# Loop semaphores given a starting count by the GpSimd setup code, with their waits raised by the same amount

A Trainium2 kernel in raw Bass, reviewed for correctness before it was run.

## The reference

~~~python
import numpy as np
import jax
import jax.numpy as jnp
def _softmax(x, axis=-1):
    return jax.nn.softmax(x, axis=axis)
def _gelu(x):
    return jax.nn.gelu(x, approximate=True)
def _silu(x):
    return jax.nn.silu(x)
def _sigmoid(x):
    return jax.nn.sigmoid(x)
def _layernorm(x, axis=-1, eps=1e-05):
    m = jnp.mean(x, axis=axis, keepdims=True)
    v = jnp.var(x, axis=axis, keepdims=True)
    return (x - m) / jnp.sqrt(v + eps)
def _scatter_add(tgt, idx, src, axis=0):
    return tgt.at[idx].add(src)
def _segment_sum(src, seg, n):
    return jax.ops.segment_sum(src, seg, n)
kernel_name = 'mk_prb_d1_jaxref_r4_551a56'
def setup_inputs(seed: int=0):
    np.random.seed(seed)
    _w = jnp.asarray
    def _L0_attn_setup():
        import jax, jax.numpy as jnp
        import numpy as np
        EPS = 1e-06
        CAP = 15.0
        NH = 8
        def soft_cap(x, cap=CAP):
            return cap * jnp.tanh(x / cap)
        def _mlstm_scan(q, k, v, i_pre, f_pre):
            B, S, nh, DQ = q.shape
            DV = v.shape[-1]
            scale = DQ ** (-0.5)
            def step(carry, xs):
                C, n, m = carry
                q_t, k_t, v_t, i_t, f_t = xs
                f_log = jax.nn.log_sigmoid(f_t)
                m_new = jnp.maximum(f_log + m, i_t)
                F = jnp.exp(f_log + m - m_new)
                I = jnp.exp(i_t - m_new)
                C_new = F[..., None, None] * C + (I[..., None] * k_t)[..., :, None] * v_t[..., None, :]
                n_new = F[..., None] * n + I[..., None] * k_t
                qs = q_t * scale
                h_num = jnp.einsum('bhd,bhdv->bhv', qs, C_new)
                qn = jnp.einsum('bhd,bhd->bh', qs, n_new)
                denom = jnp.maximum(jnp.abs(qn), jnp.exp(-m_new)) + EPS
                h = h_num / denom[..., None]
                return ((C_new, n_new, m_new), h)
            C0 = jnp.zeros((B, nh, DQ, DV), q.dtype)
            n0 = jnp.zeros((B, nh, DQ), q.dtype)
            m0 = jnp.zeros((B, nh), q.dtype)
            to_s = lambda a: jnp.moveaxis(a, 1, 0)
            (Cf, nf, mf), hs = jax.lax.scan(step, (C0, n0, m0), (to_s(q), to_s(k), to_s(v), to_s(i_pre), to_s(f_pre)))
            return (jnp.moveaxis(hs, 0, 1), (Cf, nf, mf))
        def _multihead_norm(h, gamma):
            h32 = h.astype(jnp.float32)
            mu = jnp.mean(h32, axis=-1, keepdims=True)
            var = jnp.mean((h32 - mu) ** 2, axis=-1, keepdims=True)
            hn = (h32 - mu) * jax.lax.rsqrt(var + EPS)
            return (hn * gamma).astype(h.dtype)
        def _reference_tuple_inner(x, Wq, Wk, Wv, Wog, Wig, big, Wfg, bfg, gamma, Wout):
            B, S, D = x.shape
            q = x @ Wq.T
            k = x @ Wk.T
            v = x @ Wv.T
            o_preact = x @ Wog.T
            i_pre = soft_cap(x @ Wig.T + big)
            f_pre = soft_cap(x @ Wfg.T + bfg)
            q = q.reshape(B, S, NH, -1)
            k = k.reshape(B, S, NH, -1)
            v = v.reshape(B, S, NH, -1)
            h, state = _mlstm_scan(q, k, v, i_pre, f_pre)
            h_norm = _multihead_norm(h, gamma).reshape(B, S, -1)
            h_out = jax.nn.sigmoid(o_preact) * h_norm
            y = h_out @ Wout.T
            return (y, *state)
        key = jax.random.key(seed)
        ks = jax.random.split(key, 12)
        B, S, D = (2, 512, 512)
        QK, V = (D // 2, D)
        DHV = V // NH
        s = lambda fan_in: 1.0 / np.sqrt(fan_in)
        return {'x': jax.random.normal(ks[0], (B, S, D), jnp.float32), 'Wq': jax.random.normal(ks[1], (QK, D), jnp.float32) * s(D), 'Wk': jax.random.normal(ks[2], (QK, D), jnp.float32) * s(D), 'Wv': jax.random.normal(ks[3], (V, D), jnp.float32) * s(D), 'Wog': jax.random.normal(ks[4], (V, D), jnp.float32) * s(D), 'Wig': jax.random.normal(ks[5], (NH, D), jnp.float32) * s(D), 'big': jax.random.normal(ks[6], (NH,), jnp.float32) * 0.1, 'Wfg': jax.random.normal(ks[7], (NH, D), jnp.float32) * s(D), 'bfg': jax.random.normal(ks[8], (NH,), jnp.float32) * 0.1 + 3.0, 'gamma': jnp.ones((NH, DHV), jnp.float32), 'Wout': jax.random.normal(ks[9], (D, V), jnp.float32) * s(V)}
    _L0_attn_in = _L0_attn_setup()
    def _L0_ffn_setup():
        import jax, jax.numpy as jnp
        import numpy as np
        DIM_IN = 512
        DIM_HIDDEN = 2048
        key = jax.random.key(seed)
        k_x, k_g, k_u, k_d = jax.random.split(key, 4)
        s_in = 1.0 / np.sqrt(DIM_IN)
        s_hid = 1.0 / np.sqrt(DIM_HIDDEN)
        x = jax.random.normal(k_x, (4, 512, DIM_IN), dtype=jnp.float32)
        w_gate = jax.random.uniform(k_g, (DIM_HIDDEN, DIM_IN), jnp.float32, -s_in, s_in)
        w_up = jax.random.uniform(k_u, (DIM_HIDDEN, DIM_IN), jnp.float32, -s_in, s_in)
        w_down = jax.random.uniform(k_d, (DIM_IN, DIM_HIDDEN), jnp.float32, -s_hid, s_hid)
        return {'x': x, 'w_gate': w_gate, 'w_up': w_up, 'w_down': w_down}
    _L0_ffn_in = _L0_ffn_setup()
    _d = {'L0_attn_x': _L0_attn_in['x'], 'L0_attn_Wq': _L0_attn_in['Wq'], 'L0_attn_Wk': _L0_attn_in['Wk'], 'L0_attn_Wv': _L0_attn_in['Wv'], 'L0_attn_Wog': _L0_attn_in['Wog'], 'L0_attn_Wig': _L0_attn_in['Wig'], 'L0_attn_big': _L0_attn_in['big'], 'L0_attn_Wfg': _L0_attn_in['Wfg'], 'L0_attn_bfg': _L0_attn_in['bfg'], 'L0_attn_gamma': _L0_attn_in['gamma'], 'L0_attn_Wout': _L0_attn_in['Wout'], 'L0_ffn_w_gate': _L0_ffn_in['w_gate'], 'L0_ffn_w_up': _L0_ffn_in['w_up'], 'L0_ffn_w_down': _L0_ffn_in['w_down']}
    _x0 = _d['L0_attn_x']
    _d['L0_attn_x'] = jax.random.normal(jax.random.fold_in(jax.random.key(seed), 1), (8, 1024, 512), dtype=_x0.dtype)
    del _x0
    return _d
def reference(L0_attn_x, L0_attn_Wq, L0_attn_Wk, L0_attn_Wv, L0_attn_Wog, L0_attn_Wig, L0_attn_big, L0_attn_Wfg, L0_attn_bfg, L0_attn_gamma, L0_attn_Wout, L0_ffn_w_gate, L0_ffn_w_up, L0_ffn_w_down):
    def _L0_attn_ref(x, Wq, Wk, Wv, Wog, Wig, big, Wfg, bfg, gamma, Wout):
        import jax, jax.numpy as jnp
        import numpy as np
        EPS = 1e-06
        CAP = 15.0
        NH = 8
        def soft_cap(x, cap=CAP):
            return cap * jnp.tanh(x / cap)
        def _mlstm_scan(q, k, v, i_pre, f_pre):
            B, S, nh, DQ = q.shape
            DV = v.shape[-1]
            scale = DQ ** (-0.5)
            def step(carry, xs):
                C, n, m = carry
                q_t, k_t, v_t, i_t, f_t = xs
                f_log = jax.nn.log_sigmoid(f_t)
                m_new = jnp.maximum(f_log + m, i_t)
                F = jnp.exp(f_log + m - m_new)
                I = jnp.exp(i_t - m_new)
                C_new = F[..., None, None] * C + (I[..., None] * k_t)[..., :, None] * v_t[..., None, :]
                n_new = F[..., None] * n + I[..., None] * k_t
                qs = q_t * scale
                h_num = jnp.einsum('bhd,bhdv->bhv', qs, C_new)
                qn = jnp.einsum('bhd,bhd->bh', qs, n_new)
                denom = jnp.maximum(jnp.abs(qn), jnp.exp(-m_new)) + EPS
                h = h_num / denom[..., None]
                return ((C_new, n_new, m_new), h)
            C0 = jnp.zeros((B, nh, DQ, DV), q.dtype)
            n0 = jnp.zeros((B, nh, DQ), q.dtype)
            m0 = jnp.zeros((B, nh), q.dtype)
            to_s = lambda a: jnp.moveaxis(a, 1, 0)
            (Cf, nf, mf), hs = jax.lax.scan(step, (C0, n0, m0), (to_s(q), to_s(k), to_s(v), to_s(i_pre), to_s(f_pre)))
            return (jnp.moveaxis(hs, 0, 1), (Cf, nf, mf))
        def _multihead_norm(h, gamma):
            h32 = h.astype(jnp.float32)
            mu = jnp.mean(h32, axis=-1, keepdims=True)
            var = jnp.mean((h32 - mu) ** 2, axis=-1, keepdims=True)
            hn = (h32 - mu) * jax.lax.rsqrt(var + EPS)
            return (hn * gamma).astype(h.dtype)
        def _reference_tuple_inner(x, Wq, Wk, Wv, Wog, Wig, big, Wfg, bfg, gamma, Wout):
            B, S, D = x.shape
            q = x @ Wq.T
            k = x @ Wk.T
            v = x @ Wv.T
            o_preact = x @ Wog.T
            i_pre = soft_cap(x @ Wig.T + big)
            f_pre = soft_cap(x @ Wfg.T + bfg)
            q = q.reshape(B, S, NH, -1)
            k = k.reshape(B, S, NH, -1)
            v = v.reshape(B, S, NH, -1)
            h, state = _mlstm_scan(q, k, v, i_pre, f_pre)
            h_norm = _multihead_norm(h, gamma).reshape(B, S, -1)
            h_out = jax.nn.sigmoid(o_preact) * h_norm
            y = h_out @ Wout.T
            return (y, *state)
        return _reference_tuple_inner(x, Wq, Wk, Wv, Wog, Wig, big, Wfg, bfg, gamma, Wout)[0]
    def _L0_ffn_ref(x, w_gate, w_up, w_down):
        import jax, jax.numpy as jnp
        import numpy as np
        DIM_IN = 512
        DIM_HIDDEN = 2048
        gate = jnp.einsum('bsd,hd->bsh', x, w_gate)
        up = jnp.einsum('bsd,hd->bsh', x, w_up)
        gated = jax.nn.silu(gate) * up
        return jnp.einsum('bsh,dh->bsd', gated, w_down)
    x = L0_attn_x
    xn = _layernorm(x, axis=-1)
    x = x + _L0_attn_ref(xn, L0_attn_Wq, L0_attn_Wk, L0_attn_Wv, L0_attn_Wog, L0_attn_Wig, L0_attn_big, L0_attn_Wfg, L0_attn_bfg, L0_attn_gamma, L0_attn_Wout) + _L0_ffn_ref(xn, L0_ffn_w_gate, L0_ffn_w_up, L0_ffn_w_down)
    return x
_drawn_inputs = setup_inputs
def setup_inputs(seed=0):
    import zlib
    import numpy as np
    out = dict(_drawn_inputs(seed))
    spreads = {'L0_attn_gamma': (1.0, 0.2)}
    factors = {'L0_attn_big': 64.0}
    for name, (base, spread) in spreads.items():
        noise = np.random.default_rng([zlib.crc32(name.encode()), seed]).standard_normal(out[name].shape)
        drawn = base * np.exp(spread * noise) if base else spread * noise
        out[name] = jnp.asarray(drawn.astype(out[name].dtype))
    for name, factor in factors.items():
        out[name] = (out[name] * factor).astype(out[name].dtype)
    return out
~~~

## The kernel before

This version passed the check below.

Parts that the change does not touch are left out, as marked.

~~~python
from contextlib import ExitStack
import concourse.bass as bass
from concourse import mybir
ALU = mybir.AluOpType
ACT = mybir.ActivationFunctionType
AX = mybir.AxisListType
F32 = mybir.dt.float32
F32R = mybir.dt.float32r
F16 = mybir.dt.float16
BF16 = mybir.dt.bfloat16
I32 = mybir.dt.int32
R_MAX = bass.bass_isa.ReduceOp.max
P = 128
D = 512
KC = D // P
BATCH, SEQ = 8, 1024
BLOCK = 256
NCH = BLOCK // P
NB = BATCH * SEQ // BLOCK
PER_SEQ = SEQ // BLOCK
NH, DQ, DV = 8, 32, 64
NG = 2
HG = NH // NG
VW = DV + 2
GW = HG * VW
HID = 2048
NJ = HID // P
GR = 40
NU = 2 * NH * DQ
XS = 2.0 ** 8
WS = 2.0 ** 14
HS = 2.0 ** -50
OS = 2.0 ** 10
MASKED = -30000.0
CAP = 15.0
LN_EPS, EPS = 1e-5, 1e-6
USES = (["gates", "q", "k", "v0", "v1", "ffn0", "ffn1", "ffn2", "ffn3", "wT", "wbc", "ffn4", "kT", "ffn5", "o0",
         "ffn6", "st0", "ffn7", "ffn8", "st1", "ffn9", "ffn10", "st2", "ffn11", "hoT0", "ffn12", "st3", "o1",
         "ffn13", "att0", "ffn14", "ffn15", "xT0", "xT1", "hoT1", "att1"])
NUSE = len(USES)
assert NUSE % 3 == 0
TELLS = [n for n in USES if not n.startswith("xT")]
def bank_no(name):
    return USES.index(name) % 3
def uses_told(b, before=NUSE):
    return sum(n in TELLS for n in USES[b:before:3])
AFTER = {j: [] for j in range(NJ)}
AFTER[2] = ["stats"]
AFTER[3] = ["wT", "wbc"]
AFTER[4] = ["kT", "es0"]
AFTER[5] = ["o0", "mean_var"]
AFTER[6] = ["es1", "pv0"]
AFTER[7] = ["xn"]
AFTER[8] = ["es2", "pv1", "center0"]
AFTER[9] = ["scale0"]
AFTER[10] = ["heads0", "es3", "pv2"]
AFTER[11] = ["hoT0"]
AFTER[12] = ["pv3", "o1", "center1"]
AFTER[13] = ["att0", "scale1"]
AFTER[14] = ["heads1"]
AFTER[15] = ["xT0", "xT1", "hoT1"]
WCOLS = {"gates": KC * GR, "qk": KC * NU, "v": KC * D, "o": KC * D, "g": KC * HID, "u": KC * HID, "d": NJ * D,
         "out": KC * D}
WNAMES = list(WCOLS)
HALF = 8192
ROUNDS = [(1, ["gates", "qk", "v", "o"]), (0, ["g"]), (1, ["u"]), (0, ["d"]), (1, ["out"])]
NS = len(WNAMES)
U_ROUND = 2
DVE_OWN = 55
class Count:
    def __init__(self, sem, per):
        self.sem, self.per, self.k = sem, per, 0
    def step(self, ins):
        self.k += 1
        ins.then_inc(self.sem, 1)
    def settle(self, eng, i):
        eng.wait_ge(self.sem, i * self.per + self.k)
    def close(self):
        assert self.k == self.per, (self.k, self.per)
def mlstm_mlp_kernel(nc, x, w_dram, gate_bias, gamma, out):
    ctx = ExitStack()
    with ctx:
        def sb(name, shape, dt):
            return ctx.enter_context(nc.sbuf_tensor(name, shape, dt))
        def pb(name):
            return ctx.enter_context(nc.psum_tensor(name, [P, 512], F32))
        def sem(name):
            return ctx.enter_context(nc.semaphore(name))
        wt = {n: sb(f"parts_{n}", [P, 2, c], F16) for n, c in WCOLS.items()}
        w_gates = wt["gates"][:, :, :].rearrange("p h (k f) -> p h k f", k=KC)
        w_qk = wt["qk"][:, :, :].rearrange("p h (k f) -> p h k f", k=KC)
# ... lines 92 to 94 left out
        w_u = wt["u"][:, :, :].rearrange("p h (k f) -> p h k f", k=KC)
        w_d = wt["d"][:, :, :].rearrange("p h (j f) -> p h j f", j=NJ)
        w_out = wt["out"][:, :, :].rearrange("p h (k f) -> p h k f", k=KC)
        ident = sb("ident", [P, P], F32)
        ident_b = sb("ident_b", [P, P], BF16)
        mask = sb("mask", [P, HG, P], BF16)
        spread = sb("spread", [P, NG, P], F32)
        diag = sb("diag", [P, NH], F32)
        own_head = sb("own_head", [P, GW], F32)
        restart = sb("restart", [NH, BLOCK], F32)
        keep = sb("keep", [P, NB + 1], F32)
        amax = sb("amax", [P, NS], F32)
        amax_all = sb("amax_all", [P, NS], F32)
        pow2 = sb("pow2", [P, NS], F32)
        wscale = sb("wscale", [P, NS], F32)
        unscale = sb("unscale", [P, NS + 2], F32)
        bias = sb("bias", [GR, 1], F32)
        gam = sb("gam", [P, KC], F32)
        half_pow = sb("half_pow", [P, NH], F32)
        ln_eps = sb("ln_eps", [P, NCH], F32)
        xs = sb("xs", [P, NCH], F32)
        minus_xs = sb("minus_xs", [P, NCH], F32)
        sc = {n: i for i, n in enumerate(WNAMES)}
        xt = sb("xt", [P, KC, 2, BLOCK], F16)
        pair_r = sb("pair_r", [P, NH, P], F32R)
        pair_l = sb("pair_l", [P, BLOCK], F32R)
        sizes = [("qs", 512), ("qi", 512), ("qb", 2048), ("kf", 512), ("kt", 512), ("v", NCH * NH * VW), ("to", 512),
                 ("pm", 1024), ("tg", 256), ("lf", 256), ("ip", 256), ("bc", 256), ("mm", 256), ("uu", 256),
                 ("aa", 256), ("wr", 256), ("uhl", 256), ("state", NG * GW), ("upd", GW), ("num", NH * VW),
                 ("sq", 512), ("hof", 512), ("hoh", 512), ("tt", 512), ("hh", 768), ("res", 1024), ("wtok", NCH * 72),
                 ("small", 160)]
        first_x = max(sum(n for _, n in sizes), 2 * HALF - 2048)
        cols = first_x + 2048
        arena = sb("arena", [P, cols], F32)
        at, off = {}, 0
        for name, n in sizes:
            at[name] = arena[:, off:off + n]
            off += n
        stage = [arena[:, 0:HALF], arena[:, HALF:2 * HALF]]
# ... lines 134 to 155 left out
        HB = 3
# ... lines 157 to 182 left out
        x_loaded = sem("x_loaded")
        out_stored = sem("out_stored")
        res_copied = sem("res_copied")
        res_done = sem("res_done")
        work_full = sem("work_full")
        work_free = [sem(f"work_free{n}") for n in range(3)]
        stats_ready = sem("stats_ready")
        factors_ready = sem("factors_ready")
# ... lines 191 to 199 left out
        s_full = sem("s_full")
        exp_done = sem("exp_done")
        p_ready = sem("p_ready")
        qb_ready = sem("qb_ready")
        qi_ready = sem("qi_ready")
        pv_full = sem("pv_full")
        num_ready = sem("num_ready")
        state_ready = sem("state_ready")
        centered = sem("centered")
        squared = sem("squared")
        var_ready = sem("var_ready")
        rd_ready = sem("rd_ready")
        ho_ready = sem("ho_ready")
        ho_hi = sem("ho_hi")
        tanh_done = sem("tanh_done")
        h_hi = sem("h_hi")
        h_ready = sem("h_ready")
        acc_full = sem("acc_full")
        acc_free = sem("acc_free")
        act_own = sem("act_own")
        dve_own = sem("dve_own")
        pool_own = sem("pool_own")
        def bank(name):
            return work[bank_no(name)]
        def free_of(name):
            return work_free[bank_no(name)]
        def wait_bank(eng, i, name):
            n, b = USES.index(name), bank_no(name)
            eng.wait_ge(work_free[b], i * uses_told(b) + uses_told(b, n))
            if n >= 3 and USES[n - 3].startswith("xT"):
                eng.wait_ge(xt_ready, NCH * (i + 1) + int(USES[n - 3][-1]) + 1)
        def wait_full(eng, i, name):
            eng.wait_ge(work_full, i * NUSE + USES.index(name) + 1)
        def wait_drained(eng, i, name):
            b = bank_no(name)
            eng.wait_ge(work_free[b], i * uses_told(b) + uses_told(b, USES.index(name)) + 1)
        block = ctx.enter_context(nc.Block())
        x_blocks = x.rearrange("(i c p) d -> i p c d", c=NCH, p=P)
        out_blocks = out.rearrange("(i c p) d -> i p c d", c=NCH, p=P)
        @block.sync
        def _(sp):
            sp.dma_start(bias[:, :], gate_bias).then_inc(small_loaded, 16)
            sp.dma_start(gam[:, :], gamma).then_inc(small_loaded, 16)
            for r, (half, names) in enumerate(ROUNDS):
                if r >= 2:
                    sp.wait_ge(w_split, sum(len(n) for _, n in ROUNDS[:r - 1]))
                o = 0
                for n in names:
                    sp.dma_start(stage[half][:, o:o + WCOLS[n]], w_dram[n]).then_inc(w_loaded[r], 16)
                    o += WCOLS[n]
            sp.wait_ge(w_split, sum(len(n) for _, n in ROUNDS[:U_ROUND + 1]))
            sp.dma_start(xin, x_blocks[0, :, :, :]).then_inc(x_loaded, 16)
            with sp.Fori(0, NB) as i:
                sp.wait_ge(res_copied, NCH * (i + 1))
                sp.dma_start(xin, x_blocks[bass.ds((i + 1) % NB, 1), :, :, :]).then_inc(x_loaded, 16)
                sp.wait_ge(res_done, NCH * (i + 1))
                sp.dma_start(out_blocks[bass.ds(i, 1), :, :, :], res).then_inc(out_stored, 16)
            sp.wait_ge(x_loaded, 16 * (NB + 1))
            sp.wait_ge(out_stored, 16 * NB)
        @block.gpsimd
        def _(pool):
            g = nc.gpsimd
            own_k = [0]
            def link(ins):
                own_k[0] += 1
                ins.then_inc(pool_set, 1)
                pool.wait_ge(pool_set, own_k[0])
            link(g.memset(ident[:, :], 0.0))
            link(g.affine_select(out=ident[:, :], in_=ident[:, :], compare_op=ALU.not_equal, fill=1.0, base=0,
                                 pattern=[[-1, P]], channel_multiplier=1))
            link(g.tensor_copy(ident_b[:, :], ident[:, :]))
            link(g.memset(mask[:, :, :], 0.0))
            link(g.affine_select(out=mask[:, :, :], in_=mask[:, :, :], compare_op=ALU.is_ge, fill=MASKED, base=0,
                                 pattern=[[0, HG], [1, P]], channel_multiplier=-1))
            link(g.memset(spread[:, :, :], 0.0))
            spread4 = spread[:, :, :].rearrange("p g (h d) -> p g h d", h=HG)
            link(g.affine_select(out=spread4, in_=spread4, compare_op=ALU.not_equal, fill=1.0, base=0,
                                 pattern=[[-HG, NG], [-1, HG], [0, DQ]], channel_multiplier=1))
# ... lines 278 to 294 left out
            link(g.memset(keep[:, :], 1.0))
            link(g.memset(keep[:, 0:NB + 1:PER_SEQ], 0.0))
            link(g.memset(ln_eps[:, :], LN_EPS))
            link(g.memset(xs[:, :], XS))
            link(g.memset(minus_xs[:, :], -XS))
            g.memset(half_pow[:, :], -0.5).then_inc(consts, 1)
            done = 0
            for _, names in ROUNDS:
                a, b = sc[names[0]], sc[names[-1]] + 1
                done += len(names)
                pool.wait_ge(w_max, done)
                g.partition_all_reduce(amax_all[:, a:b], amax[:, a:b], P, R_MAX).then_inc(w_max_all, 1)
            pool.wait_ge(w_split, NS)
            link(g.memset(wr, 0.0))
            link(g.memset(tg, 0.0))
            link(g.memset(uhl.bitcast(F32), 0.0))
            link(g.memset(at["state"], 0.0))
            link(g.memset(at["qb"], 0.0))
            link(g.memset(v[:, :, :, DV:DV + 1], 1.0))
            link(g.memset(v[:, :, :, DV + 1:VW], 0.0))
            g.memset(small, 0.0).then_inc(ready_set, 1)
            pool.wait_ge(ready_set, 1)
            def norm_factors(i, own):
                own.step(g.tensor_tensor(rstd, mean_var[:, :, 1], ln_eps[:, :], ALU.add))
                own.settle(pool, i)
                own.step(g.tensor_tensor(rstd, rstd, half_pow[:, 0:NCH], ALU.pow))
                own.settle(pool, i)
                own.step(g.tensor_tensor(shift, rstd, minus_xs[:, :], ALU.mult))
                own.settle(pool, i)
                own.step(g.tensor_tensor(rstd, rstd, xs[:, :], ALU.mult))
                g.tensor_tensor(shift, shift, mean_var[:, :, 0], ALU.mult).then_inc(factors_ready, 1)
            pool.wait_ge(stats_ready, 2)
            first = Count(pool_set, 0)
            first.k = own_k[0]
            norm_factors(0, first)
            with pool.Fori(0, NB) as i:
                own = Count(pool_own, 4)
                def pair(c):
                    g.tensor_tensor(pair_r[0:GR, :, :],
                                    uhl[0:GR, c * P:(c + 1) * P].bitcast(F32).unsqueeze(1).broadcast_to((GR, NH, P)),
# ... lines 335 to 354 left out
        def _(act):
            s = nc.scalar
            n = 0
            for r, (half, names) in enumerate(ROUNDS):
                o = 0
                for name in names:
                    n += 1
                    act.wait_ge(w_scaled, r + 1)
                    s.activation(wt[name][:, 0, :], stage[half][:, o:o + WCOLS[name]], ACT.Copy,
                                 scale=wscale[:, sc[name]:sc[name] + 1]).then_inc(w_hi, 1)
# ... lines 365 to 368 left out
            def norm_x(i):
                act.wait_ge(factors_ready, i + 1)
                for c in range(NCH):
                    s.activation(xn[:, c, :], xin[:, c, :], ACT.Identity, bias=shift[:, c:c + 1],
                                 scale=rstd[:, c:c + 1]).then_inc(xn_ready, 1)
            act.wait_ge(w_unscaled, 1)
            act.wait_ge(ready_set, 1)
            norm_x(0)
            for c in range(NCH):
                act.wait_ge(first_xt, c + 1)
                x_high(0, c, (e_bank, s_bank)[c][:, :])
            with act.Fori(0, NB) as i:
                own = Count(act_own, 1)
                wait_full(act, i, "gates")
                s.activation(tg[0:GR, :], bank("gates")[0:GR, 0:BLOCK], ACT.Tanh, bias=bias[:, 0:1],
                             scale=unscale[0:GR, 0:1]).then_inc(free_of("gates"), 1)
                wait_drained(act, i, "gates")
                own.step(s.activation(lf[0:NH, :], tg[32:32 + NH, :], ACT.Exp, scale=-CAP))
                own.settle(act, i)
                s.activation(lf[0:NH, :], lf[0:NH, :], ACT.Ln, bias=1.0).then_inc(log_f_ready, 1)
                wait_full(act, i, "q")
                s.activation(at["qs"], bank("q")[:, :], ACT.Copy,
                             scale=unscale[:, NS:NS + 1]).then_inc(free_of("q"), 1)
                wait_full(act, i, "k")
                s.activation(at["kf"], bank("k")[:, :], ACT.Copy,
                             scale=unscale[:, sc["qk"]:sc["qk"] + 1]).then_inc(free_of("k"), 1)
                for c in range(NCH):
                    wait_full(act, i, f"v{c}")
                    s.activation(v[:, c, :, 0:DV], bank(f"v{c}")[:, :].rearrange("p (h e) -> p h e", h=NH), ACT.Copy,
                                 scale=unscale[:, sc["v"]:sc["v"] + 1]).then_inc(free_of(f"v{c}"), 1)
                act.wait_ge(out_stored, 16 * i)
                act.wait_ge(x_loaded, 16 * (i + 1))
                for c in range(NCH):
                    s.activation(res[:, c, :], xin[:, c, :], ACT.Copy).then_inc(res_copied, 1)
                for j in range(NJ):
                    wait_full(act, i, f"ffn{j}")
                    if j >= 2:
                        act.wait_ge(h_ready, i * NJ + j - 1)
                    s.activation(tt[:, j % 2, :], bank(f"ffn{j}")[:, 0:BLOCK], ACT.Tanh,
                                 scale=unscale[:, sc["g"]:sc["g"] + 1]).then_inc(tanh_done, 1)
                    wait_drained(act, i, f"ffn{j}")
                    s.activation(hh[:, j % HB, 0, :], tt[:, j % 2, :], ACT.Copy).then_inc(h_hi, 1)
                    if j == 2:
                        act.wait_ge(rows_ready, i + 1)
                        s.activation(we[0:72, :], wr[0:72, :], ACT.Exp).then_inc(we_ready, 1)
                    for step in AFTER[j]:
                        k = int(step[-1]) if step[-1].isdigit() else 0
                        if step == "wT":
                            wait_full(act, i, "wT")
                            s.activation(at["wtok"], bank("wT")[:, 0:NCH * 72], ACT.Copy).then_inc(free_of("wT"), 1)
                        elif step.startswith("es"):
                            act.wait_ge(e_full, i * 4 + k + 1)
                            if k >= 2:
                                act.wait_ge(pv_full, i * 4 + k - 1)
                            s.activation(pm[:, k % 2, :], e_bank[:, :], ACT.Exp).then_inc(exp_done, 1)
                        elif step in ("o0", "o1"):
                            wait_full(act, i, step)
                            act.wait_ge(ho_ready, i * NCH + k)
                            s.activation(to, bank(step)[:, :], ACT.Tanh,
                                         scale=unscale[:, sc["o"]:sc["o"] + 1]).then_inc(free_of(step), 1)
                        elif step.startswith("pv"):
                            act.wait_ge(pv_full, i * 4 + k + 1)
                            act.wait_ge(ho_ready, i * NCH + k // 2)
                            s.activation(num[:, HG * (k % 2):HG * (k % 2) + HG, :],
                                         o_bank[:, 0:GW].rearrange("p (h e) -> p h e", h=HG),
                                         ACT.Copy).then_inc(num_ready, 1)
                        elif step.startswith("center"):
                            act.wait_ge(centered, i * NCH + k + 1)
                            s.activation(sq, num[:, :, 0:DV], ACT.Square).then_inc(squared, 1)
                        elif step.startswith("hoT"):
                            wait_full(act, i, step)
                            s.activation(ho[:, 0, :, :], bank(step)[:, :].rearrange("p (k t) -> p k t", k=KC),
                                         ACT.Copy).then_inc(ho_hi, 1)
                        elif step == "xn":
                            act.wait_ge(xt_ready, NCH * (i + 1))
                            norm_x(i + 1)
                        elif step.startswith("xT"):
                            wait_full(act, i, step)
                            x_high(i, k, bank(step)[:, :])
                own.close()
        @block.vector
        def _(dve):
# ... lines 451 to 533 left out
            with dve.Fori(0, NB) as i:
# ... lines 535 to 545 left out
                for c in range(NCH):
                    span, end = slice(c * P, (c + 1) * P), c * P + P - 1
                    prev = m_carry if c == 0 else mm[0:NH, c * P - 1:c * P]
                    own.step(d.tensor_scalar(wr[0:NH, span], uu[0:NH, span], prev, -1.0, ALU.subtract, ALU.mult))
                    own.step(d.tensor_scalar(wr[32:32 + NH, span], aa[0:NH, span], uu[0:NH, end:end + 1], None,
# ... lines 551 to 565 left out
                for j in range(NJ):
# ... lines 567 to 574 left out
                    for step in AFTER[j]:
                        k_ = int(step[-1]) if step[-1].isdigit() else 0
                        if step == "stats":
                            dve.wait_ge(x_loaded, 16 * (i + 2))
                            stats(own)
                        elif step == "mean_var":
                            means()
                        elif step == "wbc":
                            wb = bank("wbc")[:, :].rearrange("p (g t) -> p g t", g=NG)
                            wait_full(dve, i, "wbc")
                            wait_drained(dve, i, "q")
                            d.tensor_tensor(at["qi"], at["qs"], bank("wbc")[:, :], ALU.mult).then_inc(qi_ready, 1)
                            d.tensor_copy(decay, wb[:, :, P - 1:BLOCK:P]).then_inc(free_of("wbc"), 1)
                        elif step == "kT":
                            wait_full(dve, i, "kT")
                            wait_drained(dve, i, "wT")
                            d.tensor_tensor(kt[:, :, :].rearrange("p c (h e) -> p c h e", h=NH),
                                            bank("kT")[:, :].rearrange("p (c h e) -> p c h e", c=NCH, h=NH),
                                            wtok[:, :, 32:32 + NH].unsqueeze(3).broadcast_to((P, NCH, NH, DQ)),
                                            ALU.mult).then_inc(free_of("kT"), 1)
                        elif step.startswith("es"):
                            dve.wait_ge(exp_done, i * 4 + k_ + 1)
                            dve.wait_ge(s_full, i * 4 + k_ + 1)
                            d.tensor_tensor(pm[:, k_ % 2, :], pm[:, k_ % 2, :], s_bank[:, :],
                                            ALU.mult).then_inc(p_ready, 1)
                        elif step.startswith("pv"):
                            c, g = k_ // 2, k_ % 2
                            wait_full(dve, i, f"st{k_}")
                            wait_drained(dve, i, "wbc")
                            d.tensor_tensor(upd, own_head[:, :], bank(f"st{k_}")[:, 0:GW],
                                            ALU.mult).then_inc(free_of(f"st{k_}"), 1)
                            wait_drained(dve, i, f"st{k_}")
                            d.scalar_tensor_tensor(out=state[:, g, :], in0=state[:, g, :],
                                                   scalar=decay[:, g, c:c + 1], in1=upd, op0=ALU.mult,
                                                   op1=ALU.add).then_inc(state_ready, 1)
                            if k_ == 3:
                                dve.wait_ge(state_ready, i * 5 + 4)
                                d.tensor_scalar(at["state"], at["state"], keep[:, bass.ds(i + 1, 1)], None,
                                                ALU.mult).then_inc(state_ready, 1)
                        elif step.startswith("center"):
                            dve.wait_ge(num_ready, i * 4 + 2 * k_ + 2)
                            own.step(d.tensor_reduce(hsum, num[:, :, 0:DV], AX.X, ALU.add))
                            own.settle(dve, i)
                            own.step(d.tensor_scalar(mu, hsum, 1.0 / DV, None, ALU.mult))
                            own.settle(dve, i)
                            d.tensor_tensor(num[:, :, 0:DV], num[:, :, 0:DV],
                                            mu.unsqueeze(2).broadcast_to((P, NH, DV)),
                                            ALU.subtract).then_inc(centered, 1)
                            own.step(d.scalar_tensor_tensor(out=den, in0=num[:, :, DV], scalar=-1.0,
                                                            in1=wtok[:, k_, 64:64 + NH], op0=ALU.mult, op1=ALU.max))
                            own.settle(dve, i)
                            own.step(d.tensor_tensor(den, den, num[:, :, DV], ALU.max))
                            own.settle(dve, i)
                            own.step(d.tensor_scalar(den, den, EPS, None, ALU.add))
                            own.settle(dve, i)
                            own.step(d.reciprocal(rden, den))
                        elif step.startswith("scale"):
                            dve.wait_ge(squared, i * NCH + k_ + 1)
                            own.step(d.tensor_reduce(vsum, sq, AX.X, ALU.add))
                            own.settle(dve, i)
# ... lines 635 to 639 left out
                        elif step.startswith("heads"):
                            dve.wait_ge(rd_ready, i * NCH + k_ + 1)
                            own.step(d.scalar_tensor_tensor(out=fac, in0=rden, scalar=OS, in1=rd, op0=ALU.mult,
                                                            op1=ALU.mult))
# ... lines 644 to 646 left out
                            own.settle(dve, i)
                            wait_drained(dve, i, f"o{k_}")
                            d.scalar_tensor_tensor(out=hof.rearrange("p (h e) -> p h e", h=NH),
                                                   in0=to.rearrange("p (h e) -> p h e", h=NH), scalar=1.0,
                                                   in1=num[:, :, 0:DV], op0=ALU.add,
                                                   op1=ALU.mult).then_inc(ho_ready, 1)
                        elif step.startswith("hoT"):
                            dve.wait_ge(ho_hi, i * NCH + k_ + 1)
                            d.tensor_tensor(ho[:, 1, :, :], bank(step)[:, :].rearrange("p (k t) -> p k t", k=KC),
                                            ho[:, 0, :, :], ALU.subtract).then_inc(free_of(step), 1)
                        elif step.startswith("xT"):
                            x_low(i + 1, k_, bank(step)[:, :])
                        elif step == "att0":
                            add_mlstm(i, 0)
                add_mlstm(i, 1)
                for c in range(NCH):
                    dve.wait_ge(acc_full, i * NCH + c + 1)
                    wait_drained(dve, i, f"att{c}")
                    d.scalar_tensor_tensor(out=res[:, c, :], in0=acc[c][:, :], scalar=unscale[:, NS + 1:NS + 2],
                                           in1=res[:, c, :], op0=ALU.mult, op1=ALU.add).then_inc(res_done, 1)
                own.close()
        @block.tensor
        def _(pe):
# ... lines 670 to 678 left out
                return mm_
            def by_token(dst, c, w):
                span = slice(c * P, (c + 1) * P)
                for k in range(KC):
                    mm_ = three(dst, (xt[:, k, 0, span], xt[:, k, 1, span]), (w[:, 0, k, :], w[:, 1, k, :]),
                                k == 0, k == KC - 1)
                return mm_
            pe.wait_ge(consts, 1)
            for c in range(NCH):
                pe.wait_ge(xn_ready, c + 1)
                for k in range(KC):
                    tr = t.transpose((e_bank, s_bank)[c][:, k * P:(k + 1) * P], xn[:, c, k * P:(k + 1) * P],
                                     ident[:, :])
                tr.then_inc(first_xt, 1)
            with pe.Fori(0, NB) as i:
                def down(j):
                    pe.wait_ge(h_ready, i * NJ + j + 1)
                    for c in range(NCH):
                        if j == 0:
                            pe.wait_ge(res_done, i * NCH)
                        span = slice(c * P, (c + 1) * P)
                        h = hh[:, j % HB, :, :]
                        mm_ = three(acc[c][:, :], (h[:, 0, span], h[:, 1, span]), (w_d[:, 0, j, :], w_d[:, 1, j, :]),
                                    j == 0, j == NJ - 1)
                        if j == NJ - 1:
                            mm_.then_inc(acc_full, 1)
                def project(c):
                    wait_drained(pe, i, f"hoT{c}")
                    for n in range(KC):
                        mm_ = three(bank(f"att{c}")[:, :], (ho[:, 0, n, :], ho[:, 1, n, :]),
                                    (w_out[:, 0, n, :], w_out[:, 1, n, :]), n == 0, n == KC - 1)
                    mm_.then_inc(work_full, 1)
                pe.wait_ge(xt_ready, NCH * (i + 1))
                wait_bank(pe, i, "gates")
                by_feature(bank("gates")[0:GR, 0:BLOCK], w_gates, 0, GR).then_inc(work_full, 1)
                for name, f in (("q", 0), ("k", NH * DQ)):
                    wait_bank(pe, i, name)
                    for g in range(NG):
                        mm_ = by_feature(bank(name)[:, g * BLOCK:(g + 1) * BLOCK], w_qk, f + g * P, f + (g + 1) * P)
                    mm_.then_inc(work_full, 1)
                for c in range(NCH):
                    wait_bank(pe, i, f"v{c}")
                    by_token(bank(f"v{c}")[:, :], c, w_v).then_inc(work_full, 1)
                for j in range(NJ):
                    name = f"ffn{j}"
                    wait_bank(pe, i, name)
                    by_feature(bank(name)[:, 0:BLOCK], w_g, j * P, (j + 1) * P)
                    by_feature(bank(name)[:, BLOCK:2 * BLOCK], w_u, j * P, (j + 1) * P).then_inc(work_full, 1)
                    if j >= 2:
                        down(j - 2)
                    for step in AFTER[j]:
                        k = int(step[-1]) if step[-1].isdigit() else 0
                        if step in USES:
                            wait_bank(pe, i, step)
                        if step == "wT":
                            pe.wait_ge(we_ready, i + 1)
                            for c in range(NCH):
                                tr = t.transpose(bank(step)[:, c * 72:(c + 1) * 72], we[0:72, c * P:(c + 1) * P],
                                                 ident[0:72, 0:72])
                            tr.then_inc(work_full, 1)
                        elif step == "wbc":
                            for g in range(NG):
                                mm_ = t.matmul(bank(step)[:, g * BLOCK:(g + 1) * BLOCK], spread[0:72, g, :],
                                               we[0:72, :], start=True, stop=True)
                            mm_.then_inc(work_full, 1)
                        elif step == "kT":
                            wait_drained(pe, i, "k")
                            for c in range(NCH):
                                for g in range(NG):
                                    n = c * NG + g
                                    tr = t.transpose(bank(step)[:, n * P:(n + 1) * P], kf[:, g, c * P:(c + 1) * P],
                                                     ident[:, :])
                            tr.then_inc(work_full, 1)
                        elif step.startswith("es"):
                            c, g = k // 2, k % 2
                            span = slice(c * P, (c + 1) * P)
                            pe.wait_ge(pair_ready, i * NCH + c + 1)
                            pe.wait_ge(exp_done, i * 4 + k)
                            t.matmul(e_bank[:, :], ident_b[:, :], mask[:, :, :], start=True, stop=False)
                            t.matmul(e_bank[:, :], pair_l[:, span], pair_r[:, g * HG:(g + 1) * HG, :], start=False,
                                     stop=True).then_inc(e_full, 1)
                            pe.wait_ge(qb_ready, (i + 1) * HG)
                            pe.wait_ge(p_ready, i * 4 + k)
                            t.matmul(s_bank[:, :], kf[:, g, span], qb[:, g, :, span], start=True,
                                     stop=True).then_inc(s_full, 1)
                        elif step in ("o0", "o1"):
                            by_token(bank(step)[:, :], k, w_o).then_inc(work_full, 1)
                        elif step.startswith("pv"):
                            c, g = k // 2, k % 2
                            span = slice(c * P, (c + 1) * P)
                            pe.wait_ge(qi_ready, i + 1)
                            pe.wait_ge(state_ready, i * 5 + (k - 1 if c else 0))
                            pe.wait_ge(num_ready, i * 4 + k)
                            t.matmul(o_bank[:, 0:GW], qi[:, g, span], state[:, g, :], start=True, stop=False,
                                     skip_group_check=True)
                            wait_drained(pe, i, f"v{c}")
                            pe.wait_ge(p_ready, i * 4 + k + 1)
                            for h in range(HG):
                                mm_ = t.matmul(o_bank[:, h * VW:(h + 1) * VW], pm[:, k % 2, h * P:(h + 1) * P],
                                               v[:, c, g * HG + h, :], start=False, stop=(h == HG - 1),
                                               skip_group_check=True)
                            mm_.then_inc(pv_full, 1)
                            wait_bank(pe, i, f"st{k}")
                            wait_drained(pe, i, "kT")
                            t.matmul(bank(f"st{k}")[:, 0:GW], kt[:, c, g * P:(g + 1) * P],
                                     v[:, c, g * HG:(g + 1) * HG, :], start=True,
                                     stop=True).then_inc(work_full, 1)
                        elif step.startswith("hoT"):
                            pe.wait_ge(ho_ready, i * NCH + k + 1)
                            for n in range(KC):
                                tr = t.transpose(bank(step)[:, n * P:(n + 1) * P], hof[:, n * P:(n + 1) * P],
                                                 ident[:, :])
                            tr.then_inc(work_full, 1)
                        elif step == "att0":
                            project(0)
                        elif step.startswith("xT"):
                            pe.wait_ge(xn_ready, NCH * (i + 1) + k + 1)
                            for n in range(KC):
                                tr = t.transpose(bank(step)[:, n * P:(n + 1) * P], xn[:, k, n * P:(n + 1) * P],
                                                 ident[:, :])
                            tr.then_inc(work_full, 1)
                down(NJ - 2)
                down(NJ - 1)
                wait_bank(pe, i, "att1")
                project(1)
def kernel(L0_attn_x, L0_attn_Wq, L0_attn_Wk, L0_attn_Wv, L0_attn_Wog, L0_attn_Wig, L0_attn_big, L0_attn_Wfg,
           L0_attn_bfg, L0_attn_gamma, L0_attn_Wout, L0_ffn_w_gate, L0_ffn_w_up, L0_ffn_w_down):
    import numpy as np
# ... lines 807 to 825 left out
    ap = {n: nc.dram_tensor(f"{n}_dram", a.shape, F32, kind="ExternalInput").ap() for n, a in arrays.items()}
    out = nc.dram_tensor("out_dram", (BATCH * SEQ, D), F32, kind="ExternalOutput").ap()
# ... lines 828 to 831 left out
~~~

## The change

Several semaphores say that a buffer or bank is free, so their first-trip waits were for a count of zero and were met by nothing. The change introduces `START = 1` and has GpSimd raise ten of these semaphores once, after the arena has been cleared, by small memsets of a scratch column `begun`. Every wait on them is raised by `START`. The first trip is then released by a real increment ordered after setup, and later trips keep their relative counts.

~~~diff
--- before.py
+++ after.py
@@ -65,8 +65,9 @@
 HALF = 8192
 ROUNDS = [(1, ["gates", "qk", "v", "o"]), (0, ["g"]), (1, ["u"]), (0, ["d"]), (1, ["out"])]
 NS = len(WNAMES)
 U_ROUND = 2
+START = 1
 DVE_OWN = 55
 class Count:
     def __init__(self, sem, per):
         self.sem, self.per, self.k = sem, per, 0
@@ -110,8 +111,9 @@
         unscale = sb("unscale", [P, NS + 2], F32)
         bias = sb("bias", [GR, 1], F32)
         gam = sb("gam", [P, KC], F32)
         half_pow = sb("half_pow", [P, NH], F32)
+        begun = sb("begun", [P, 1], F32)
         ln_eps = sb("ln_eps", [P, NCH], F32)
         xs = sb("xs", [P, NCH], F32)
         minus_xs = sb("minus_xs", [P, NCH], F32)
         sc = {n: i for i, n in enumerate(WNAMES)}
@@ -224,16 +226,16 @@
         def free_of(name):
             return work_free[bank_no(name)]
         def wait_bank(eng, i, name):
             n, b = USES.index(name), bank_no(name)
-            eng.wait_ge(work_free[b], i * uses_told(b) + uses_told(b, n))
+            eng.wait_ge(work_free[b], START + i * uses_told(b) + uses_told(b, n))
             if n >= 3 and USES[n - 3].startswith("xT"):
                 eng.wait_ge(xt_ready, NCH * (i + 1) + int(USES[n - 3][-1]) + 1)
         def wait_full(eng, i, name):
             eng.wait_ge(work_full, i * NUSE + USES.index(name) + 1)
         def wait_drained(eng, i, name):
             b = bank_no(name)
-            eng.wait_ge(work_free[b], i * uses_told(b) + uses_told(b, USES.index(name)) + 1)
+            eng.wait_ge(work_free[b], START + i * uses_told(b) + uses_told(b, USES.index(name)) + 1)
         block = ctx.enter_context(nc.Block())
         x_blocks = x.rearrange("(i c p) d -> i p c d", c=NCH, p=P)
         out_blocks = out.rearrange("(i c p) d -> i p c d", c=NCH, p=P)
         @block.sync
@@ -251,12 +253,12 @@
             sp.dma_start(xin, x_blocks[0, :, :, :]).then_inc(x_loaded, 16)
             with sp.Fori(0, NB) as i:
                 sp.wait_ge(res_copied, NCH * (i + 1))
                 sp.dma_start(xin, x_blocks[bass.ds((i + 1) % NB, 1), :, :, :]).then_inc(x_loaded, 16)
-                sp.wait_ge(res_done, NCH * (i + 1))
+                sp.wait_ge(res_done, START + NCH * (i + 1))
                 sp.dma_start(out_blocks[bass.ds(i, 1), :, :, :], res).then_inc(out_stored, 16)
             sp.wait_ge(x_loaded, 16 * (NB + 1))
-            sp.wait_ge(out_stored, 16 * NB)
+            sp.wait_ge(out_stored, START + 16 * NB)
         @block.gpsimd
         def _(pool):
             g = nc.gpsimd
             own_k = [0]
@@ -311,8 +313,10 @@
             link(g.memset(at["state"], 0.0))
             link(g.memset(at["qb"], 0.0))
             link(g.memset(v[:, :, :, DV:DV + 1], 1.0))
             link(g.memset(v[:, :, :, DV + 1:VW], 0.0))
+            for started in (*work_free, out_stored, res_done, exp_done, p_ready, num_ready, ho_ready, state_ready):
+                g.memset(begun[:, :], 0.0).then_inc(started, START)
             g.memset(small, 0.0).then_inc(ready_set, 1)
             pool.wait_ge(ready_set, 1)
             def norm_factors(i, own):
                 own.step(g.tensor_tensor(rstd, mean_var[:, :, 1], ln_eps[:, :], ALU.add))
@@ -395,9 +399,9 @@
                 for c in range(NCH):
                     wait_full(act, i, f"v{c}")
                     s.activation(v[:, c, :, 0:DV], bank(f"v{c}")[:, :].rearrange("p (h e) -> p h e", h=NH), ACT.Copy,
                                  scale=unscale[:, sc["v"]:sc["v"] + 1]).then_inc(free_of(f"v{c}"), 1)
-                act.wait_ge(out_stored, 16 * i)
+                act.wait_ge(out_stored, START + 16 * i)
                 act.wait_ge(x_loaded, 16 * (i + 1))
                 for c in range(NCH):
                     s.activation(res[:, c, :], xin[:, c, :], ACT.Copy).then_inc(res_copied, 1)
                 for j in range(NJ):
@@ -422,14 +426,14 @@
                                 act.wait_ge(pv_full, i * 4 + k - 1)
                             s.activation(pm[:, k % 2, :], e_bank[:, :], ACT.Exp).then_inc(exp_done, 1)
                         elif step in ("o0", "o1"):
                             wait_full(act, i, step)
-                            act.wait_ge(ho_ready, i * NCH + k)
+                            act.wait_ge(ho_ready, START + i * NCH + k)
                             s.activation(to, bank(step)[:, :], ACT.Tanh,
                                          scale=unscale[:, sc["o"]:sc["o"] + 1]).then_inc(free_of(step), 1)
                         elif step.startswith("pv"):
                             act.wait_ge(pv_full, i * 4 + k + 1)
-                            act.wait_ge(ho_ready, i * NCH + k // 2)
+                            act.wait_ge(ho_ready, START + i * NCH + k // 2)
                             s.activation(num[:, HG * (k % 2):HG * (k % 2) + HG, :],
                                          o_bank[:, 0:GW].rearrange("p (h e) -> p h e", h=HG),
                                          ACT.Copy).then_inc(num_ready, 1)
                         elif step.startswith("center"):
@@ -592,9 +596,9 @@
                                             bank("kT")[:, :].rearrange("p (c h e) -> p c h e", c=NCH, h=NH),
                                             wtok[:, :, 32:32 + NH].unsqueeze(3).broadcast_to((P, NCH, NH, DQ)),
                                             ALU.mult).then_inc(free_of("kT"), 1)
                         elif step.startswith("es"):
-                            dve.wait_ge(exp_done, i * 4 + k_ + 1)
+                            dve.wait_ge(exp_done, START + i * 4 + k_ + 1)
                             dve.wait_ge(s_full, i * 4 + k_ + 1)
                             d.tensor_tensor(pm[:, k_ % 2, :], pm[:, k_ % 2, :], s_bank[:, :],
                                             ALU.mult).then_inc(p_ready, 1)
                         elif step.startswith("pv"):
@@ -607,13 +611,13 @@
                             d.scalar_tensor_tensor(out=state[:, g, :], in0=state[:, g, :],
                                                    scalar=decay[:, g, c:c + 1], in1=upd, op0=ALU.mult,
                                                    op1=ALU.add).then_inc(state_ready, 1)
                             if k_ == 3:
-                                dve.wait_ge(state_ready, i * 5 + 4)
+                                dve.wait_ge(state_ready, START + i * 5 + 4)
                                 d.tensor_scalar(at["state"], at["state"], keep[:, bass.ds(i + 1, 1)], None,
                                                 ALU.mult).then_inc(state_ready, 1)
                         elif step.startswith("center"):
-                            dve.wait_ge(num_ready, i * 4 + 2 * k_ + 2)
+                            dve.wait_ge(num_ready, START + i * 4 + 2 * k_ + 2)
                             own.step(d.tensor_reduce(hsum, num[:, :, 0:DV], AX.X, ALU.add))
                             own.settle(dve, i)
                             own.step(d.tensor_scalar(mu, hsum, 1.0 / DV, None, ALU.mult))
                             own.settle(dve, i)
@@ -694,9 +698,9 @@
                 def down(j):
                     pe.wait_ge(h_ready, i * NJ + j + 1)
                     for c in range(NCH):
                         if j == 0:
-                            pe.wait_ge(res_done, i * NCH)
+                            pe.wait_ge(res_done, START + i * NCH)
                         span = slice(c * P, (c + 1) * P)
                         h = hh[:, j % HB, :, :]
                         mm_ = three(acc[c][:, :], (h[:, 0, span], h[:, 1, span]), (w_d[:, 0, j, :], w_d[:, 1, j, :]),
                                     j == 0, j == NJ - 1)
@@ -752,28 +756,28 @@
                         elif step.startswith("es"):
                             c, g = k // 2, k % 2
                             span = slice(c * P, (c + 1) * P)
                             pe.wait_ge(pair_ready, i * NCH + c + 1)
-                            pe.wait_ge(exp_done, i * 4 + k)
+                            pe.wait_ge(exp_done, START + i * 4 + k)
                             t.matmul(e_bank[:, :], ident_b[:, :], mask[:, :, :], start=True, stop=False)
                             t.matmul(e_bank[:, :], pair_l[:, span], pair_r[:, g * HG:(g + 1) * HG, :], start=False,
                                      stop=True).then_inc(e_full, 1)
                             pe.wait_ge(qb_ready, (i + 1) * HG)
-                            pe.wait_ge(p_ready, i * 4 + k)
+                            pe.wait_ge(p_ready, START + i * 4 + k)
                             t.matmul(s_bank[:, :], kf[:, g, span], qb[:, g, :, span], start=True,
                                      stop=True).then_inc(s_full, 1)
                         elif step in ("o0", "o1"):
                             by_token(bank(step)[:, :], k, w_o).then_inc(work_full, 1)
                         elif step.startswith("pv"):
                             c, g = k // 2, k % 2
                             span = slice(c * P, (c + 1) * P)
                             pe.wait_ge(qi_ready, i + 1)
-                            pe.wait_ge(state_ready, i * 5 + (k - 1 if c else 0))
-                            pe.wait_ge(num_ready, i * 4 + k)
+                            pe.wait_ge(state_ready, START + i * 5 + (k - 1 if c else 0))
+                            pe.wait_ge(num_ready, START + i * 4 + k)
                             t.matmul(o_bank[:, 0:GW], qi[:, g, span], state[:, g, :], start=True, stop=False,
                                      skip_group_check=True)
                             wait_drained(pe, i, f"v{c}")
-                            pe.wait_ge(p_ready, i * 4 + k + 1)
+                            pe.wait_ge(p_ready, START + i * 4 + k + 1)
                             for h in range(HG):
                                 mm_ = t.matmul(o_bank[:, h * VW:(h + 1) * VW], pm[:, k % 2, h * P:(h + 1) * P],
                                                v[:, c, g * HG + h, :], start=False, stop=(h == HG - 1),
                                                skip_group_check=True)
@@ -783,9 +787,9 @@
                             t.matmul(bank(f"st{k}")[:, 0:GW], kt[:, c, g * P:(g + 1) * P],
                                      v[:, c, g * HG:(g + 1) * HG, :], start=True,
                                      stop=True).then_inc(work_full, 1)
                         elif step.startswith("hoT"):
-                            pe.wait_ge(ho_ready, i * NCH + k + 1)
+                            pe.wait_ge(ho_ready, START + i * NCH + k + 1)
                             for n in range(KC):
                                 tr = t.transpose(bank(step)[:, n * P:(n + 1) * P], hof[:, n * P:(n + 1) * P],
                                                  ident[:, :])
                             tr.then_inc(work_full, 1)
~~~

## The check

The check is the build for the chip, then a run in the instruction-level simulator with its race detector on. The run must end, and the outputs must be finite and agree with the reference within bounds. The ways it can end:

A. it passes
B. a data race: two accesses to the same memory (SBUF, PSUM or DRAM) that nothing orders, a PSUM bank conflict among them
C. a semaphore race: a wait that different increments can meet, or an increment or clear that is not ordered with a wait and can change what the wait sees
D. deadlock or hang: instructions wait on each other for ever, whether the build finds the cycle, the simulator stops, or the run times out
E. NaN or inf turns up in an output or on the way
F. wrong values: finite, but they differ from the reference by more than the check allows
G. a read of memory that was never written or still holds another tile's data, or an access out of bounds
H. the build refuses the kernel: no space, an operand or instruction that the hardware rules do not allow, or a check of the builder such as low-precision accumulation
I. the chip stops the program with an error

## The review, before the run

**Coverage of the waits.** The started semaphores are three `work_free`, `out_stored`, `res_done`, `exp_done`, `p_ready`, `num_ready`, `ho_ready` and `state_ready`.
- `work_free` is waited on only through `wait_bank` and `wait_drained`, and both have `START`.
- `out_stored`: ACT before `res`, and SP at the end. Both are raised.
- `res_done`: SP and `down(0)`. `exp_done`: DVE and PE `es`. `p_ready`: PE `es` and `pv`. All are raised.
- `num_ready`: DVE `center` and PE `pv`. `state_ready`: PE `pv` and DVE at `k_ == 3`. All are raised.
- `ho_ready`: ACT `o0`/`o1` and `pv`, PE `hoT`. All are raised.

A missed wait would be one count weak and would race. None is visible. The elided Pool and DVE lines cannot be checked directly.

**Counts.** Banks 0, 1 and 2 tell 11, 12 and 11 times a trip.
- On trip 0, `gates` waits for work_free[0] ≥ 1 (Pool), and `v0` for ≥ 2 (Pool plus the `gates` drain).
- On trip 1, `gates` waits for ≥ 12, which is 1 + 11.
- `state_ready` gains 5 a trip, so the `k_ == 3` wait is 1 + 5i + 4.
- `out_stored` ends at 1 + 16·32 = 513, which is the final wait.

**Order of Pool's increment against the usual one.** Each semaphore's normal producer sits behind a wait that needs Pool's count.
- `exp_done`: PE waits ≥ 1, then e_full, then ACT increments.
- `p_ready`: PE waits ≥ 1, then s_full, then DVE increments.
- `num_ready` and `state_ready`: PE `pv0` waits ≥ 1 before pv_full and `st0`.
- `ho_ready`: ACT `o0` waits ≥ 1, and `heads0` waits for `o0` to drain.
- `res_done`: `down(0)` waits ≥ 1 before acc_full.
- `work_free`: `wait_bank` comes before the fill that its drain answers.

No later increment can stand in for Pool's.

**`out_stored` mixes +1 and +16.** The Trainium skill's page on DMA says to dedicate a DMA semaphore, start it at zero and wait for multiples of 16. This use breaks that advice. Arithmetically it holds: ACT takes ≥ 1 before copying `res`. SP issues store i only after res_copied and res_done of that trip, so at 1 + 16i every counted store has landed in full. A builder rule against mixing remains possible.

**Deadlock.** Pool raises the counts after `pool.wait_ge(w_split, NS)`, which depends only on setup. `ready_set` follows. No loop instruction is needed to release it.

**`begun`, the least trusted place.** Ten instructions run `g.memset(begun[:, :], 0.0)` on the same column with no `link` and no wait between them. The memsets directly before them are all linked. These are same-engine write-after-write pairs.
- On the chip each Q7 core writes its own 16 partitions in order, all values are 0.0, and nobody reads `begun`, so no result can change.
- `norm_factors` already relies on in-order completion: the unsettled `rstd` write is published by the later `factors_ready` increment.
- A detector that demands a semaphore for any same-engine overlap would still report these writes. No visible code that passed has an unwaited same-engine overwrite outside PE accumulation, so this stays open.

**Space.** The visible SBUF tensors come to about 212,250 bytes per partition against roughly 212,992 usable. A 4-byte column fits, even padded to 32, unless the elided lines allocate more.

**Expressions.** `START + i * ...` puts an int on the left of a loop expression. `NCH * (i + 1)` shows reflected multiply works, so reflected add very likely does too.

**Other checks.** `own_k` is untouched by the unlinked memsets, so `first.k` still matches `pool_set`. PSUM traffic, shapes, dtypes and numerics are unchanged. Nothing reads uninitialised memory through `begun`.

Chances: A 57%, B 24%, C 7%, D 2%, E 0.5%, F 1%, G 0.5%, H 7%, I 1%.

Forecast: A.

## The result

The version failed with a data race.

~~~text
RaceCondition: Single-core race (core 0)
WRITE(begun) without proper synchronization with prior op WRITE(begun) which is Pool instruction #48, but this WRITE is only synchronized with Pool instructions through #47.
Prior Instruction I-194 :  PL Memset wait:S[pool_set]>=35 out=[dt.float32@begun_set:[[1, 128], [1, 1]]] mode=Const constant=0  update:S[work_free0]++1
Current Instruction I-195 :  PL Memset out=[dt.float32@begun_set:[[1, 128], [1, 1]]] mode=Const constant=0  update:S[work_free1]++1
~~~

## The repair

A later version passed the same check. Against the failing version:

~~~diff
--- before.py
+++ after.py
@@ -106,19 +106,19 @@
         keep = sb("keep", [P, NB + 1], F32)
         amax = sb("amax", [P, NS], F32)
         amax_all = sb("amax_all", [P, NS], F32)
         pow2 = sb("pow2", [P, NS], F32)
         wscale = sb("wscale", [P, NS], F32)
         unscale = sb("unscale", [P, NS + 2], F32)
         bias = sb("bias", [GR, 1], F32)
         gam = sb("gam", [P, KC], F32)
         half_pow = sb("half_pow", [P, NH], F32)
-        begun = sb("begun", [P, 1], F32)
+        begun = sb("begun", [1, 10], F32)
         ln_eps = sb("ln_eps", [P, NCH], F32)
         xs = sb("xs", [P, NCH], F32)
         minus_xs = sb("minus_xs", [P, NCH], F32)
         sc = {n: i for i, n in enumerate(WNAMES)}
         xt = sb("xt", [P, KC, 2, BLOCK], F16)
         pair_r = sb("pair_r", [P, NH, P], F32R)
         pair_l = sb("pair_l", [P, BLOCK], F32R)
         sizes = [("qs", 512), ("qi", 512), ("qb", 2048), ("kf", 512), ("kt", 512), ("v", NCH * NH * VW), ("to", 512),
                  ("pm", 1024), ("tg", 256), ("lf", 256), ("ip", 256), ("bc", 256), ("mm", 256), ("uu", 256),
@@ -308,20 +308,21 @@
                 g.partition_all_reduce(amax_all[:, a:b], amax[:, a:b], P, R_MAX).then_inc(w_max_all, 1)
             pool.wait_ge(w_split, NS)
             link(g.memset(wr, 0.0))
             link(g.memset(tg, 0.0))
             link(g.memset(uhl.bitcast(F32), 0.0))
             link(g.memset(at["state"], 0.0))
             link(g.memset(at["qb"], 0.0))
             link(g.memset(v[:, :, :, DV:DV + 1], 1.0))
             link(g.memset(v[:, :, :, DV + 1:VW], 0.0))
-            for started in (*work_free, out_stored, res_done, exp_done, p_ready, num_ready, ho_ready, state_ready):
-                g.memset(begun[:, :], 0.0).then_inc(started, START)
+            for n, started in enumerate((*work_free, out_stored, res_done, exp_done, p_ready, num_ready, ho_ready,
+                                         state_ready)):
+                g.memset(begun[0:1, n:n + 1], 0.0).then_inc(started, START)
             g.memset(small, 0.0).then_inc(ready_set, 1)
             pool.wait_ge(ready_set, 1)
             def norm_factors(i, own):
                 own.step(g.tensor_tensor(rstd, mean_var[:, :, 1], ln_eps[:, :], ALU.add))
                 own.settle(pool, i)
                 own.step(g.tensor_tensor(rstd, rstd, half_pow[:, 0:NCH], ALU.pow))
                 own.settle(pool, i)
                 own.step(g.tensor_tensor(shift, rstd, minus_xs[:, :], ALU.mult))
                 own.settle(pool, i)
~~~

## Which parts matter

Each of these was run through the same check:

- only the part of the repair at lines 115 to 115 (from `begun = sb("begun", [P, 1], F32)`) of the failing version: failed with a data race, as before
- only the part of the repair at lines 317 to 318 (from `for started in (*work_free, out_stored, res_done, exp_done, p_ready, n`) of the failing version: was refused by the build ("IndexError: slice (Some(1), Some(2), None) for dimension 1 is out of range [0, 1] for [128, 1] /   line 833, in kernel: mlstm_mlp_kernel(nc, ap["x"], {n: ap[f"w_{n}"] for n in WNAMES}, ap["gate_bias"], ap["gamma"], out) /   line 261, in mlstm_mlp_kernel: @block.gpsimd")

## Why

**The fault.** These lines of the change cause it:

`for started in (*work_free, out_stored, res_done, exp_done, p_ready, num_ready, ho_ready, state_ready):`
`g.memset(begun[:, :], 0.0).then_inc(started, START)`

The tuple holds ten semaphores, three from `work_free` and seven named ones. Pool therefore issues ten memsets, and every one writes the whole of `begun`, which is `[P, 1]`. Each memset increments a different semaphore, and Pool waits on none of them before it issues the next.

**How the message arises.** The memset before the loop is `link(g.memset(v[:, :, :, DV + 1:VW], 0.0))`. `link` adds an increment of `pool_set` and a `pool.wait_ge(pool_set, own_k[0])`. That wait appears on the first memset of the loop, I-194, as `wait:S[pool_set]>=35`.

I-194 writes `begun` and updates `work_free0`. I-195, the second memset, writes the same `begun` and updates `work_free1`, and its line carries no wait. Pool is thus known to have seen its own instructions through #47 complete, while the earlier write of `begun` is #48. The checker reports exactly this: "only synchronized with Pool instructions through #47". It does not accept Pool's program order as ordering these two writes of the same bytes. The later memsets of the loop repeat the pattern, but the report stops at the first pair.

**The repair.** It has two parts, and they work only together:
- `begun = sb("begun", [1, 10], F32)` gives one column for each semaphore.
- `enumerate` with `g.memset(begun[0:1, n:n + 1], 0.0).then_inc(started, START)` sends each memset to its own column.

After both, no two of the ten memsets share a byte, so there is nothing left to order. This removes the overlap itself; it does not hide one that remains.

The part runs agree. With only the new tile shape, `begun[:, :]` still names the whole tile in every memset, and the check failed with a data race as before. With only the new loop, the slice 1:2 falls outside the single column of the `[P, 1]` tile, and the build refused it with an IndexError.

**What has nothing to do with it.** The repair leaves untouched `START`, all the raised waits, the +1 on `out_stored` beside its DMA increments of 16, and the unlinked `g.memset(small, 0.0).then_inc(ready_set, 1)` after the loop. The repaired version passes with all of them in place, so none of them fails this check.

**What the evidence does not settle.** Keeping 128 partitions with a `[P, 10]` tile and one column per memset was not run. Keeping the single column and waiting on each `started` semaphore before the next memset was not run either. Whether the drop from 128 partitions to one matters is not shown; the reported conflict needs only separate columns.

## On a chip

The fault would very probably do no harm on a chip, and only the checker objects. This rests on the code: all ten writes store 0.0, `begun` is new in this change and no changed line reads it, and each semaphore increment rides on its own memset. The Trainium skill's GPSIMD Engine Reference adds that each Q7 core serves its own fixed 16 partitions of every instruction, so different cores do not write the same bytes here; no chip run is shown.

## The review in hindsight

The review named the cause exactly, as "the least trusted place", but chose A and gave B 24%.

Two steps carried it the wrong way. The first was "no result can change", which is an argument about the chip, whereas the check includes a race detector that compares accesses and not values.

The second was "`norm_factors` already relies on in-order completion". There the unsettled write goes to `rstd`, and the next Pool instruction touches `shift` and `mean_var`, so no bytes overlap. That pattern lets a later Pool increment publish an earlier Pool write to another engine. It says nothing about Pool overwriting its own unfinished write.

The code held a closer precedent: `link(g.memset(keep[:, :], 1.0))` followed by `link(g.memset(keep[:, 0:NB + 1:PER_SEQ], 0.0))`. That is the same kind of pair, two Pool memsets on overlapping bytes, with a wait between them. In `norm_factors` too, every repeated use of `rstd` or `shift` has an `own.settle(pool, i)` in between. The review's own remark that no visible passing code had an unwaited same-engine overwrite outside PE accumulation pointed to B.

The counts, the deadlock argument and the mixed increments on `out_stored` were judged rightly for this check; the repaired version keeps them and passes. Whether a chip accepts a DMA semaphore that starts at 1 is not shown.

## What to carry to other kernels

When dummy instructions are added only to carry semaphore increments, check their output operand like any other write: several of them on the same bytes with no wait between them were a write-after-write race to this detector, even on one engine (Pool here), with equal values and no reader. Give each its own bytes, and change the tile shape together with the slices. A precedent in passing code closes such a doubt only if its accesses really overlap.
